# A change to a kernel

A Trainium2 kernel in Tile for eight cores. Each change is traced through the code before it is run; then its result is given, and at the end why.

## The inputs

From the reference program:

~~~python
kernel_name = 'mk_flamingo_gated_d1_seqx_r2_3557a7'
~~~

The reference program's inputs, by name, type and shape, before any split over the cores:

~~~text
x: bfloat16 [16, 512, 512]
ctx_1024: bfloat16 [16, 512, 512]
g_xattn: bfloat16 [1]
g_ffn: bfloat16 [1]
L0_xattn_Wq: bfloat16 [512, 1024]
L0_xattn_Wk: bfloat16 [512, 1024]
L0_xattn_Wv: bfloat16 [512, 1024]
L0_xattn_Wo: bfloat16 [1024, 512]
L0_ffn_W_r: bfloat16 [512, 512]
L0_ffn_W_k: bfloat16 [512, 512]
L0_ffn_W_v: bfloat16 [512, 512]
L0_ffn_mu_r: bfloat16 [512]
L0_ffn_mu_k: bfloat16 [512]
~~~

## The kernel

This version passes the check below.

~~~python
from concourse import mybir
import concourse.bass as bass
from concourse.libnrt import PhysicalAddress, get_dma_mask_from_physical, logical_to_physical_core_id
F32 = mybir.dt.float32
BF = mybir.dt.bfloat16
I32 = mybir.dt.int32
AF = mybir.ActivationFunctionType
ALU = mybir.AluOpType
B = 2
S = 512
D = 512
H = 16
NP = 8
VW = 66
EPS = 1e-5
CLAMP = 60.0
def input_shard_spec():
    ax = ("core_a", "core_b", "hbm")
    return {"x": (ax, None, None), "ctx_1024": (ax, None, None)}
def kernel(tc, ins, outs):
    nc = tc.nc
    out = outs[0]
    x_d, c_d = ins["x"], ins["ctx_1024"]
    groups = [list(range(8))]
    with (
        tc.sbuf_pool(name="const", bufs=1) as cst,
        tc.sbuf_pool(name="work", bufs=2) as wk,
        tc.sbuf_pool(name="recv", bufs=1) as rp,
        tc.psum_pool(name="ps_s", bufs=2) as ps_s,
        tc.psum_pool(name="ps_m", bufs=2) as ps_m,
        tc.psum_pool(name="ps_o", bufs=1) as ps_o,
        tc.psum_pool(name="ps_t", bufs=1) as ps_t,
    ):
        x_sb = [cst.tile([128, 4, D], BF, name=f"x{b}") for b in range(B)]
        c_sb = [wk.tile([128, 4, D], BF, name="raw", bufs=3) for b in range(B)]
        wq = cst.tile([128, 4, 1024], BF, name="wq")
        wk_ = cst.tile([128, 4, 1024], BF, name="wk_")
        wv = cst.tile([128, 4, 1024], BF, name="wv")
        wo = cst.tile([128, 8, D], BF, name="wo")
        wfrT = cst.tile([128, 4, D], BF, name="wfrT")
        wfkT = cst.tile([128, 4, D], BF, name="wfkT")
        wfvT = cst.tile([128, 4, D], BF, name="wfvT")
        def load_act(dst, src, b, lo=0, hi=4):
            nc.sync.dma_start(out=dst[:, lo:hi, :],
                              in_=src[b].rearrange("(t p) d -> p t d", p=128)[:, lo:hi, :])
        def load_w(dst, name, lo=None, hi=None):
            src = ins[name].rearrange("(c p) n -> p c n", p=128)
            if lo is None:
                nc.sync.dma_start(out=dst[:], in_=src)
            else:
                nc.sync.dma_start(out=dst[:, :, lo:hi], in_=src[:, :, lo:hi])
        load_act(c_sb[0], c_d, 0, 0, 2)
        load_act(c_sb[0], c_d, 0, 2, 4)
        load_act(x_sb[0], x_d, 0)
        load_w(wk_, "L0_xattn_Wk", 0, 512)
        load_w(wq, "L0_xattn_Wq", 0, 512)
        load_w(wv, "L0_xattn_Wv", 0, 512)
        load_w(wk_, "L0_xattn_Wk", 512, 1024)
        load_w(wq, "L0_xattn_Wq", 512, 1024)
        load_w(wv, "L0_xattn_Wv", 512, 1024)
        mu = cst.tile([128, 2, 4], BF, name="mu")
        g_raw = cst.tile([128, 2], BF, name="g_raw")
        wfk = wk.tile([128, 4, D], BF, name="raw", bufs=3)
        load_w(wfk, "L0_ffn_W_k")
        load_act(c_sb[1], c_d, 1)
        load_act(x_sb[1], x_d, 1)
        load_w(wo, "L0_xattn_Wo")
        nc.sync.dma_start(out=mu[:, 0, :], in_=ins["L0_ffn_mu_r"].rearrange("(c p) -> p c", p=128))
        nc.sync.dma_start(out=mu[:, 1, :], in_=ins["L0_ffn_mu_k"].rearrange("(c p) -> p c", p=128))
        nc.sync.dma_start(out=g_raw[:, 0:1], in_=ins["g_xattn"][:].partition_broadcast(128))
        nc.sync.dma_start(out=g_raw[:, 1:2], in_=ins["g_ffn"][:].partition_broadcast(128))
        wfr = wk.tile([128, 4, D], BF, name="raw", bufs=3)
        load_w(wfr, "L0_ffn_W_r")
        wfv = wk.tile([128, 4, D], BF, name="raw", bufs=3)
        load_w(wfv, "L0_ffn_W_v")
        ident = cst.tile([128, 128], BF, name="ident")
        nc.gpsimd.memset(ident[:], 1.0)
        nc.gpsimd.affine_select(ident[:], ident[:], [[-1, 128]], ALU.is_equal, 0.0,
                                base=0, channel_multiplier=1)
        vaug = [cst.tile([128, 4, H, VW], BF, name=f"vaug{b}") for b in range(B)]
        nc.gpsimd.memset(vaug[0][:, :, :, 64:66], 1.0)
        band = cst.tile([128, 2, 384], BF, name="band")
        nc.gpsimd.memset(band[:], 8.0 * CLAMP)
        for lo, sgn in ((0, -1), (256, 1)):
            blk = band[:, :, lo:lo + 128]
            nc.gpsimd.affine_select(blk, blk, [[0, 2], [sgn, 128]], ALU.is_ge, -16384.0,
                                    base=0, channel_multiplier=-sgn)
        nc.gpsimd.memset(vaug[1][:, :, :, 64:66], 1.0)
        every = [rp.tile([128, 7, D], BF, name=f"every{i}") for i in range(4)]
        for e in every:
            nc.gpsimd.memset(e[:].rearrange("p r d -> p (r d)").bitcast(F32), 0.0)
        muf = cst.tile([128, 2, 4], F32, name="muf")
        mub = cst.tile([128, 4, 128], BF, name="mub")
        gt = cst.tile([128, 2], F32, name="gt")
        rcs = cst.tile([128, 32, 4], F32, name="rcs")
        def small_consts():
            nc.vector.tensor_copy(muf[:], mu[:])
            nc.gpsimd.tensor_copy(mub[:], mu[:, 1, :].unsqueeze(2).to_broadcast([128, 4, 128]))
            nc.scalar.activation(gt[:], g_raw[:], AF.Tanh)
            nc.vector.tensor_scalar(gt[:, 1:2], gt[:, 1:2], 0.5, None, ALU.mult)
        def rstd_of(eng, var, n):
            v = wk.tile([128, n], F32, name=f"nv{n}")
            eng.tensor_scalar(v[:], var, EPS, None, ALU.add)
            y = wk.tile([128, n], F32, name=f"ny{n}", bufs=4)
            yi = y[:].bitcast(I32)
            eng.tensor_scalar(yi, v[:].bitcast(I32), -0.5, float(0x5F3759DF), ALU.mult, ALU.add)
            q = wk.tile([128, n], F32, name=f"nq{n}")
            for _ in range(2):
                eng.tensor_tensor(q[:], y[:], y[:], ALU.mult)
                eng.tensor_tensor(q[:], q[:], v[:], ALU.mult)
                eng.tensor_scalar(q[:], q[:], -0.5, 1.5, ALU.mult, ALU.add)
                eng.tensor_tensor(y[:], y[:], q[:], ALU.mult)
            return y
        def transpose_block(dst, src, on_act=False):
            pt = ps_t.tile([128, 512], BF, name="pt")
            for c in range(4):
                nc.tensor.transpose(pt[:, c * 128:(c + 1) * 128], src[:, c * 128:(c + 1) * 128], ident[:])
            res = pt[:, 0:512].rearrange("p (c t) -> p c t", c=4)
            if on_act:
                nc.scalar.activation(dst, res, AF.Copy)
            else:
                nc.vector.tensor_copy(dst, res)
        def stats(mv, src):
            st = wk.tile([128, 6], F32, name="st")
            nc.vector.bn_stats(st[:], src)
            nc.vector.bn_aggr(mv, st[:])
        cT = [None] * B
        xnT = [None] * B
        def prep_c(b, ts, on_act):
            if cT[b] is None:
                cT[b] = wk.tile([128, 4, S], BF, name="cT")
            for t in ts:
                transpose_block(cT[b][:, :, t * 128:(t + 1) * 128], c_sb[b][:, t, :], on_act)
        mv4 = {}
        def prep_x_stats(b, eng):
            mv = wk.tile([128, 4, 2], F32, name="mv4")
            for t in range(4):
                stats(mv[:, t, :], x_sb[b][:, t, :])
            mv4[b] = (mv, rstd_of(eng, mv[:, :, 1], 4))
        def prep_x(b, ts):
            if xnT[b] is None:
                xnT[b] = wk.tile([128, 4, S], BF, name="xnT")
            mv, rs = mv4[b]
            for t in ts:
                xn = wk.tile([128, D], BF, name="xn", bufs=2)
                nc.vector.tensor_scalar(xn[:], x_sb[b][:, t, :], mv[:, t, 0:1], rs[:, t:t + 1],
                                        ALU.subtract, ALU.mult)
                transpose_block(xnT[b][:, :, t * 128:(t + 1) * 128], xn[:], on_act=t % 2 == 1)
        def transpose_weight(raw, dst):
            for t in range(4):
                transpose_block(dst[:, :, t * 128:(t + 1) * 128], raw[:, t, :], on_act=t % 2 == 1)
        def proj_v(b, t, n):
            pm = ps_m.tile([128, 512], F32, name="pm")
            for c in range(4):
                nc.tensor.matmul(pm[:], lhsT=cT[b][:, c, t * 128:(t + 1) * 128],
                                 rhs=wv[:, c, n * 512:(n + 1) * 512], start=c == 0, stop=c == 3)
            nc.scalar.activation(vaug[b][:, t, n * 8:(n + 1) * 8, 0:64],
                                 pm[:].rearrange("p (h d) -> p h d", h=8), AF.Copy)
        kT, qT = {}, {}
        def proj(dst, nm, w, src, b, p):
            pm = ps_m.tile([128, 512], F32, name="pm")
            for c in range(4):
                nc.tensor.matmul(pm[:], lhsT=w[:, c, p * 128:(p + 1) * 128], rhs=src[b][:, c, :],
                                 start=c == 0, stop=c == 3)
            t = wk.tile([128, S], BF, name=nm, bufs=12)
            nc.scalar.activation(t[:], pm[:], AF.Copy)
            dst[b, p] = t
        def proj_k(b, p):
            proj(kT, "kT", wk_, cT, b, p)
        def proj_q(b, p):
            proj(qT, "qT", wq, xnT, b, p)
        def kblocks(i):
            return [j for j in (i - 1, i, i + 1) if 0 <= j < 4]
        def scores(b, i, p):
            js = kblocks(i)
            w = 128 * len(js)
            k, q = kT[b, p], qT[b, p]
            sp = ps_s.tile([128, 2, 512], F32, name="sp")
            for n, j in enumerate(js):
                for h in range(2):
                    nc.tensor.matmul(sp[:, h, n * 128:(n + 1) * 128],
                                     lhsT=k[64 * h:64 * h + 64, j * 128:(j + 1) * 128],
                                     rhs=q[64 * h:64 * h + 64, i * 128:(i + 1) * 128], start=True, stop=True)
            sc = wk.tile([128, 2, 384], F32, name="sc", bufs=3)
            off = 128 if i == 0 else 0
            nc.vector.scalar_tensor_tensor(sc[:, :, 0:w], sp[:, :, 0:w], -8.0 * CLAMP,
                                           band[:, :, off:off + w], ALU.max, ALU.min)
            return sc
        def expo(b, i, p, sc):
            w = 128 * len(kblocks(i))
            PT = wk.tile([128, 2, 384], BF, name="PT", bufs=4)
            nc.scalar.activation(PT[:, :, 0:w], sc[:, :, 0:w], AF.Exp, scale=0.125)
            return PT
        ons, pos, ots = {}, {}, {}
        def attend(b, i, p, PT):
            js = kblocks(i)
            r = b * 4 + i
            if p == 0:
                ons[r] = wk.tile([128, 1024], BF, name="on", bufs=2)
            if p % 2 == 0:
                pos[r] = ps_o.tile([128, 4, 65], F32, name="po")
            po = pos[r]
            for h in range(2):
                for n, j in enumerate(js):
                    nc.tensor.matmul(po[:, 2 * (p % 2) + h, :], lhsT=PT[:, h, n * 128:(n + 1) * 128],
                                     rhs=vaug[b][:, j, 2 * p + h, 0:65],
                                     start=n == 0, stop=n == len(js) - 1)
            if p % 2:
                rc = rcs[:, r * 4 + p // 2, :].unsqueeze(2)
                nc.vector.reciprocal(rc, po[:, :, 64:65])
                g = p // 2
                nc.vector.tensor_tensor(ons[r][:, g * 256:(g + 1) * 256].rearrange("p (h d) -> p h d", h=4),
                                        po[:, :, 0:64], rc.to_broadcast([128, 4, 64]), ALU.mult)
        def flip_on(r, half):
            if half == 0:
                ots[r] = wk.tile([128, 8, 128], BF, name="ot", bufs=2)
            transpose_block(ots[r][:, 4 * half:4 * half + 4, :], ons[r][:, 512 * half:512 * half + 512])
        x1s = {}
        x2T = {}
        mixed, kss, sgs = {}, {}, {}
        def out_proj(b, t):
            r = b * 4 + t
            pm = ps_m.tile([128, 512], F32, name="pm")
            for p in range(NP):
                nc.tensor.matmul(pm[:], lhsT=ots[r][:, p, :], rhs=wo[:, p, :],
                                 start=p == 0, stop=p == NP - 1)
            pms[r] = pm
        pms, xns = {}, {}
        def norm2(b, t):
            r = b * 4 + t
            x1 = wk.tile([128, D], F32, name="x1", bufs=3)
            nc.vector.scalar_tensor_tensor(x1[:], pms.pop(r)[:], gt[:, 0:1], x_sb[b][:, t, :], ALU.mult, ALU.add)
            x1s[r] = x1
            st = wk.tile([128, 6], F32, name="st")
            nc.vector.bn_stats(st[:], x1[:])
            mv = wk.tile([128, 2], F32, name="mv1", bufs=4)
            nc.vector.bn_aggr(mv[:], st[:])
            rs = rstd_of(nc.gpsimd, mv[:, 1:2], 1)
            nb = wk.tile([128, 1], F32, name="nb", bufs=4)
            nc.gpsimd.tensor_tensor(nb[:], mv[:, 0:1], rs[:], ALU.mult)
            nc.gpsimd.tensor_scalar(nb[:], nb[:], -1.0, None, ALU.mult)
            xns[r] = (rs, nb)
        def apply2(b, t):
            r = b * 4 + t
            rs, nb = xns[r]
            xn = wk.tile([128, D], BF, name="xn", bufs=2)
            nc.scalar.activation(xn[:], x1s[r][:], AF.Identity, bias=nb[:], scale=rs[:])
            xns[r] = xn
        def turn(b, t):
            r = b * 4 + t
            x2 = wk.tile([128, 4, 130], BF, name="x2T", bufs=3)
            if t == 0:
                nc.gpsimd.memset(x2[:, :, 0:2], 0.0)
            else:
                nc.gpsimd.tensor_copy(x2[:, :, 0:2], x2T[r - 1][:, :, 128:130])
            transpose_block(x2[:, :, 2:130], xns.pop(r)[:], on_act=True)
            x2T[r] = x2
        def mix(b, t):
            r = b * 4 + t
            cur = x2T[r][:, :, 2:130]
            prv = x2T[r][:, :, 1:129]
            df = wk.tile([128, 4, 128], BF, name="df", bufs=2)
            nc.vector.tensor_tensor(df[:], cur, prv, ALU.subtract)
            xr = wk.tile([128, 4, 128], BF, name="xr", bufs=2)
            xk = wk.tile([128, 4, 128], BF, name="xk", bufs=2)
            nc.vector.tensor_tensor(xk[:], df[:], mub[:], ALU.mult)
            nc.vector.tensor_tensor(xk[:], xk[:], prv, ALU.add)
            for c in range(4):
                nc.gpsimd.tensor_scalar(xr[:, c, :], df[:, c, :], muf[:, 0, c:c + 1], None, ALU.mult)
            nc.gpsimd.tensor_tensor(xr[:], xr[:], prv, ALU.add)
            mixed[r] = (xr, xk)
        def ffn_k(b, t):
            xr, xk = mixed[b * 4 + t]
            pk = ps_m.tile([128, 512], F32, name="pm")
            for n in range(4):
                for c in range(4):
                    nc.tensor.matmul(pk[:, n * 128:(n + 1) * 128], lhsT=wfkT[:, c, n * 128:(n + 1) * 128],
                                     rhs=xk[:, c, :], start=c == 0, stop=c == 3)
            ka = wk.tile([128, 512], F32, name="ka", bufs=1)
            nc.scalar.activation(ka[:], pk[:], AF.Relu)
            ks = wk.tile([128, 512], BF, name="ks")
            nc.scalar.activation(ks[:], ka[:], AF.Square)
            kss[b * 4 + t] = ks
        def ffn_r(b, t):
            xr, xk = mixed[b * 4 + t]
            pr = ps_m.tile([128, 512], F32, name="pm")
            for c in range(4):
                nc.tensor.matmul(pr[:], lhsT=xr[:, c, :], rhs=wfrT[:, c, :], start=c == 0, stop=c == 3)
            sg = wk.tile([128, D], F32, name="sg")
            nc.scalar.activation(sg[:], pr[:], AF.Tanh, scale=0.5)
            sgs[b * 4 + t] = sg
        def ffn_v(b, t):
            ks = kss.pop(b * 4 + t)
            pv = ps_m.tile([128, 512], F32, name="pm")
            for c in range(4):
                nc.tensor.matmul(pv[:], lhsT=ks[:, c * 128:(c + 1) * 128], rhs=wfvT[:, c, :], start=c == 0, stop=c == 3)
            pms[b * 4 + t] = pv
        def finish(b, t):
            sg, pv = sgs.pop(b * 4 + t), pms.pop(b * 4 + t)
            nc.vector.scalar_tensor_tensor(sg[:], sg[:], 1.0, pv[:], ALU.add, ALU.mult)
            y = wk.tile([128, D], BF, name="y")
            nc.vector.scalar_tensor_tensor(y[:], sg[:], gt[:, 1:2], x1s[b * 4 + t][:], ALU.mult, ALU.add)
            return y
        outv = out.rearrange("(r b) s d -> b s r d", r=8)
        def gather(cc, b, t, y):
            rows = slice(t * 128, (t + 1) * 128)
            nc.sync.dma_start(out=outv[b, rows, 0, :], in_=y[:])
            for arm in tc.SwitchCoreId([mybir.EngineType.Pool], n=256):
                first = arm.logical - arm.logical % 8
                phys = [logical_to_physical_core_id(first + r, arm.node_id_4, trn_type="TRN2") for r in range(8)]
                masks = [get_dma_mask_from_physical(p, phys[0]) for p in phys]
                r = arm.logical % 8
                if r:
                    to = PhysicalAddress.from_phys(phys[0])
                    cc.remote_dma(every[t][:, r - 1, :], y[:], remote_sem=cc.sems[t], pid=to.pnc,
                                  routing_id=to.rid, dma_engine_mask=masks[r])
                else:
                    if t == 0:
                        cc.wait_entry_barrier(synchronizes=[e[:] for e in every])
                    inc = sum(bin(m).count("1") for m in masks[1:])
                    cc.wait_inc(cc.sems[t], inc, acquire=[every[t][:]])
            nc.sync.dma_start(out=outv[b, rows, 1:8, :], in_=every[t][:])
        def gathers():
            for b in range(B):
                with tc.collective(replica_groups=groups, shared_outs=[e[:] for e in every], sems=4,
                                   stream=f"post{b}") as cc:
                    for t in range(4):
                        yield
                        gather(cc, b, t, finish(b, t))
            yield
        gath = gathers()
        next(gath)
        NU = 64
        units = [(r // 4, r % 4, p) for r in range(8) for p in range(NP)]
        A, Z = {}, {}
        def put(where, n, *fs):
            where.setdefault(n, []).extend(fs)
        L = lambda f, *a: (lambda: f(*a))
        for p in range(1, NP):
            put(Z, p - 1, L(proj_k, 0, p), L(proj_q, 0, p))
        put(Z, 0, L(proj_v, 0, 0, 0))
        put(Z, 1, L(proj_v, 0, 1, 0))
        put(Z, 3, L(proj_v, 0, 0, 1))
        put(Z, 4, L(proj_v, 0, 1, 1))
        put(Z, 5, small_consts, L(prep_x_stats, 1, nc.gpsimd))
        for k, f in enumerate((L(proj_v, 0, 2, 0), L(prep_c, 1, (0, 1), True), L(prep_x, 1, (0,)),
                               L(proj_v, 0, 2, 1), L(prep_c, 1, (2, 3), True), L(transpose_weight, wfk, wfkT),
                               L(proj_v, 0, 3, 0), L(transpose_weight, wfr, wfrT), L(proj_v, 0, 3, 1),
                               L(transpose_weight, wfv, wfvT), L(prep_x, 1, (1,)), L(prep_x, 1, (2,)),
                               L(prep_x, 1, (3,)))):
            put(Z, 7 + k, f)
        for p in range(NP):
            put(Z, 21 + 2 * p, L(proj_k, 1, p))
            put(Z, 22 + 2 * p, L(proj_q, 1, p))
        put(Z, 31, L(proj_v, 1, 0, 0))
        put(Z, 32, L(proj_v, 1, 1, 0))
        put(Z, 36, L(proj_v, 1, 0, 1))
        put(Z, 37, L(proj_v, 1, 1, 1))
        put(Z, 39, L(proj_v, 1, 2, 0))
        put(Z, 41, L(proj_v, 1, 2, 1))
        put(Z, 46, L(proj_v, 1, 3, 0))
        put(Z, 48, L(proj_v, 1, 3, 1))
        for r in range(8):
            b, t = r // 4, r % 4
            n = 8 * r
            for off, f in ((6, L(flip_on, r, 0)), (10, L(flip_on, r, 1)), (11, L(out_proj, b, t)),
                           (12, L(norm2, b, t)), (13, L(apply2, b, t)), (14, L(turn, b, t)),
                           (15, L(mix, b, t)), (16, L(ffn_k, b, t)), (17, L(ffn_r, b, t)),
                           (18, L(ffn_v, b, t)), (19, lambda: next(gath))):
                put(A, n + off, f)
        E = mybir.EngineType
        with tc.manual_schedule(engines={E.PE, E.Activation, E.DVE, E.Pool}):
            prep_c(0, range(4), True)
            prep_x_stats(0, nc.vector)
            proj_k(0, 0)
            prep_x(0, range(4))
            proj_q(0, 0)
            scs, PTs = {}, {}
            for n in range(max(A) + 1):
                if 1 <= n <= NU:
                    PTs[n - 1] = expo(*units[n - 1], scs.pop(n - 1))
                if n < NU:
                    scs[n] = scores(*units[n])
                for f in A.get(n, ()):
                    f()
                if 2 <= n < NU + 2:
                    attend(*units[n - 2], PTs.pop(n - 2))
                for f in Z.get(n, ()):
                    f()
~~~

## The check

Each version is built for the chip and then run in the instruction-level simulator with its race detector on. The run must end, and the outputs must be finite and agree with the reference within bounds. A version can fail by a data race, a semaphore race, a deadlock, NaN or inf, wrong values, a read of memory that it has not written, or a refusal by the build. The simulator fills memory that was never written with NaN and refuses most reads of bytes that still belong to an earlier tile. Tile gives a tile its slot at its first write; tiles of one tag take their slots in the order in which the code first writes them, while other ready work may be reordered; a deadlock over slots is found when the kernel is built. The race detector takes semaphore waits and drains, with what follows from them, as order. Queue order serves between TensorE's matmuls and transposes, except in the row-tile case below; on another engine it does not order a compute instruction's write after an earlier compute instruction's read, whatever the distance. It also counts as data races, when nothing orders them, two engines on one PSUM bank and 32-partition quadrant, reads included; two matmuls from different row tiles of one tiling mode into one bank and quadrant; and two Pool instructions in which different Q7 cores both read or both write the same 16 partitions, the cores being counted from each operand's start partition. A wait on an engine's compute instruction covers its earlier compute instructions. Most reads of SBUF or PSUM bytes last written under another tensor's name are refused, padding included.

## Change 1, to the kernel above

~~~diff
--- before.py
+++ after.py
@@ -51,7 +51,8 @@
                 nc.sync.dma_start(out=dst[:, :, lo:hi], in_=src[:, :, lo:hi])
         load_act(c_sb[0], c_d, 0, 0, 2)
         load_act(c_sb[0], c_d, 0, 2, 4)
-        load_act(x_sb[0], x_d, 0)
+        load_act(x_sb[0], x_d, 0, 0, 2)
+        load_act(x_sb[0], x_d, 0, 2, 4)
         load_w(wk_, "L0_xattn_Wk", 0, 512)
         load_w(wq, "L0_xattn_Wq", 0, 512)
         load_w(wv, "L0_xattn_Wv", 0, 512)
@@ -89,28 +90,28 @@
         every = [rp.tile([128, 7, D], BF, name=f"every{i}") for i in range(4)]
         for e in every:
             nc.gpsimd.memset(e[:].rearrange("p r d -> p (r d)").bitcast(F32), 0.0)
-        muf = cst.tile([128, 2, 4], F32, name="muf")
-        mub = cst.tile([128, 4, 128], BF, name="mub")
+        mub = cst.tile([128, 2, 4, 128], BF, name="mub")
         gt = cst.tile([128, 2], F32, name="gt")
         rcs = cst.tile([128, 32, 4], F32, name="rcs")
         def small_consts():
-            nc.vector.tensor_copy(muf[:], mu[:])
-            nc.gpsimd.tensor_copy(mub[:], mu[:, 1, :].unsqueeze(2).to_broadcast([128, 4, 128]))
+            nc.gpsimd.tensor_copy(mub[:], mu[:].unsqueeze(3).to_broadcast([128, 2, 4, 128]))
             nc.scalar.activation(gt[:], g_raw[:], AF.Tanh)
             nc.vector.tensor_scalar(gt[:, 1:2], gt[:, 1:2], 0.5, None, ALU.mult)
-        def rstd_of(eng, var, n):
-            v = wk.tile([128, n], F32, name=f"nv{n}")
-            eng.tensor_scalar(v[:], var, EPS, None, ALU.add)
+        def rstd_guess(var, n):
+            v = wk.tile([128, n], F32, name=f"nv{n}", bufs=3)
+            nc.vector.tensor_scalar(v[:], var, EPS, None, ALU.add)
             y = wk.tile([128, n], F32, name=f"ny{n}", bufs=4)
-            yi = y[:].bitcast(I32)
-            eng.tensor_scalar(yi, v[:].bitcast(I32), -0.5, float(0x5F3759DF), ALU.mult, ALU.add)
+            nc.vector.tensor_scalar(y[:].bitcast(I32), v[:].bitcast(I32), -0.5, float(0x5F3759DF), ALU.mult, ALU.add)
+            return v, y
+        def rstd_step(v, y, n):
             q = wk.tile([128, n], F32, name=f"nq{n}")
-            for _ in range(2):
-                eng.tensor_tensor(q[:], y[:], y[:], ALU.mult)
-                eng.tensor_tensor(q[:], q[:], v[:], ALU.mult)
-                eng.tensor_scalar(q[:], q[:], -0.5, 1.5, ALU.mult, ALU.add)
-                eng.tensor_tensor(y[:], y[:], q[:], ALU.mult)
-            return y
+            if n == 1:
+                nc.vector.scalar_tensor_tensor(q[:], y[:], y[:], v[:], ALU.mult, ALU.mult)
+            else:
+                nc.vector.tensor_tensor(q[:], y[:], y[:], ALU.mult)
+                nc.vector.tensor_tensor(q[:], q[:], v[:], ALU.mult)
+            nc.vector.tensor_scalar(q[:], q[:], -0.5, 1.5, ALU.mult, ALU.add)
+            nc.vector.tensor_tensor(y[:], y[:], q[:], ALU.mult)
         def transpose_block(dst, src, on_act=False):
             pt = ps_t.tile([128, 512], BF, name="pt")
             for c in range(4):
@@ -126,29 +127,48 @@
             nc.vector.bn_aggr(mv, st[:])
         cT = [None] * B
         xnT = [None] * B
-        def prep_c(b, ts, on_act):
+        def flip_many(dst, srcs, pt, act, dve):
+            for k, src in enumerate(srcs):
+                for c in range(4):
+                    o = k * 512 + c * 128
+                    nc.tensor.transpose(pt[:, o:o + 128], src[:, c * 128:(c + 1) * 128], ident[:])
+            res = pt.rearrange("p (t c q) -> p t c q", t=len(srcs), c=4)
+            out = dst.rearrange("p c (t q) -> p t c q", t=len(srcs))
+            for t in range(len(srcs)):
+                if t < act:
+                    nc.scalar.activation(out[:, t], res[:, t], AF.Copy)
+                else:
+                    nc.vector.tensor_copy(out[:, t], res[:, t])
+        def flip_pair(dst, srcs, act):
+            pt = ps_m.tile([128, 512], F32, name="pm")[:].bitcast(BF)
+            flip_many(dst, srcs, pt, act, 2 - act)
+        def prep_c(b, t):
             if cT[b] is None:
                 cT[b] = wk.tile([128, 4, S], BF, name="cT")
+            flip_pair(cT[b][:, :, t * 128:t * 128 + 256], [c_sb[b][:, t + k, :] for k in range(2)], 2)
+        mv4 = {}
+        def prep_x_stats(b, ts):
+            if b not in mv4:
+                mv4[b] = wk.tile([128, 4, 2], F32, name="mv4")
             for t in ts:
-                transpose_block(cT[b][:, :, t * 128:(t + 1) * 128], c_sb[b][:, t, :], on_act)
-        mv4 = {}
-        def prep_x_stats(b, eng):
-            mv = wk.tile([128, 4, 2], F32, name="mv4")
-            for t in range(4):
-                stats(mv[:, t, :], x_sb[b][:, t, :])
-            mv4[b] = (mv, rstd_of(eng, mv[:, :, 1], 4))
-        def prep_x(b, ts):
+                stats(mv4[b][:, t, :], x_sb[b][:, t, :])
+        def prep_x_rstd(b):
+            mv = mv4[b]
+            v, y = rstd_guess(mv[:, :, 1], 4)
+            rstd_step(v, y, 4)
+            rstd_step(v, y, 4)
+            mv4[b] = (mv, y)
+        def prep_x(b, t, act=1):
             if xnT[b] is None:
                 xnT[b] = wk.tile([128, 4, S], BF, name="xnT")
             mv, rs = mv4[b]
-            for t in ts:
-                xn = wk.tile([128, D], BF, name="xn", bufs=2)
-                nc.vector.tensor_scalar(xn[:], x_sb[b][:, t, :], mv[:, t, 0:1], rs[:, t:t + 1],
+            xn = wk.tile([128, 2, D], BF, name="xn2")
+            for k in range(2):
+                nc.vector.tensor_scalar(xn[:, k, :], x_sb[b][:, t + k, :], mv[:, t + k, 0:1], rs[:, t + k:t + k + 1],
                                         ALU.subtract, ALU.mult)
-                transpose_block(xnT[b][:, :, t * 128:(t + 1) * 128], xn[:], on_act=t % 2 == 1)
-        def transpose_weight(raw, dst):
-            for t in range(4):
-                transpose_block(dst[:, :, t * 128:(t + 1) * 128], raw[:, t, :], on_act=t % 2 == 1)
+            flip_pair(xnT[b][:, :, t * 128:t * 128 + 256], [xn[:, k, :] for k in range(2)], act)
+        def transpose_weight(raw, dst, t):
+            flip_pair(dst[:, :, t * 128:t * 128 + 256], [raw[:, t + k, :] for k in range(2)], 1)
         def proj_v(b, t, n):
             pm = ps_m.tile([128, 512], F32, name="pm")
             for c in range(4):
@@ -235,11 +255,20 @@
             nc.vector.bn_stats(st[:], x1[:])
             mv = wk.tile([128, 2], F32, name="mv1", bufs=4)
             nc.vector.bn_aggr(mv[:], st[:])
-            rs = rstd_of(nc.gpsimd, mv[:, 1:2], 1)
+            xns[r] = mv
+        def norm2b(b, t):
+            r = b * 4 + t
+            mv = xns[r]
+            v, y = rstd_guess(mv[:, 1:2], 1)
+            rstd_step(v, y, 1)
+            xns[r] = (mv, v, y)
+        def norm2c(b, t):
+            r = b * 4 + t
+            mv, v, y = xns[r]
+            rstd_step(v, y, 1)
             nb = wk.tile([128, 1], F32, name="nb", bufs=4)
-            nc.gpsimd.tensor_tensor(nb[:], mv[:, 0:1], rs[:], ALU.mult)
-            nc.gpsimd.tensor_scalar(nb[:], nb[:], -1.0, None, ALU.mult)
-            xns[r] = (rs, nb)
+            nc.vector.scalar_tensor_tensor(nb[:], mv[:, 0:1], -1.0, y[:], ALU.mult, ALU.mult)
+            xns[r] = (y, nb)
         def apply2(b, t):
             r = b * 4 + t
             rs, nb = xns[r]
@@ -248,11 +277,11 @@
             xns[r] = xn
         def turn(b, t):
             r = b * 4 + t
-            x2 = wk.tile([128, 4, 130], BF, name="x2T", bufs=3)
+            x2 = wk.tile([128, 4, 130], BF, name="x2T", bufs=2)
             if t == 0:
                 nc.gpsimd.memset(x2[:, :, 0:2], 0.0)
             else:
-                nc.gpsimd.tensor_copy(x2[:, :, 0:2], x2T[r - 1][:, :, 128:130])
+                nc.vector.tensor_copy(x2[:, :, 0:2], x2T[r - 1][:, :, 128:130])
             transpose_block(x2[:, :, 2:130], xns.pop(r)[:], on_act=True)
             x2T[r] = x2
         def mix(b, t):
@@ -263,10 +292,9 @@
             nc.vector.tensor_tensor(df[:], cur, prv, ALU.subtract)
             xr = wk.tile([128, 4, 128], BF, name="xr", bufs=2)
             xk = wk.tile([128, 4, 128], BF, name="xk", bufs=2)
-            nc.vector.tensor_tensor(xk[:], df[:], mub[:], ALU.mult)
+            nc.vector.tensor_tensor(xk[:], df[:], mub[:, 1], ALU.mult)
             nc.vector.tensor_tensor(xk[:], xk[:], prv, ALU.add)
-            for c in range(4):
-                nc.gpsimd.tensor_scalar(xr[:, c, :], df[:, c, :], muf[:, 0, c:c + 1], None, ALU.mult)
+            nc.gpsimd.tensor_tensor(xr[:], df[:], mub[:, 0], ALU.mult)
             nc.gpsimd.tensor_tensor(xr[:], xr[:], prv, ALU.add)
             mixed[r] = (xr, xk)
         def ffn_k(b, t):
@@ -322,10 +350,12 @@
             nc.sync.dma_start(out=outv[b, rows, 1:8, :], in_=every[t][:])
         def gathers():
             for b in range(B):
+                yield
                 with tc.collective(replica_groups=groups, shared_outs=[e[:] for e in every], sems=4,
                                    stream=f"post{b}") as cc:
                     for t in range(4):
-                        yield
+                        if t:
+                            yield
                         gather(cc, b, t, finish(b, t))
             yield
         gath = gathers()
@@ -337,18 +367,23 @@
             where.setdefault(n, []).extend(fs)
         L = lambda f, *a: (lambda: f(*a))
         for p in range(1, NP):
-            put(Z, p - 1, L(proj_k, 0, p), L(proj_q, 0, p))
+            put(Z, p - 1, L(proj_q, 0, p))
+        for p in range(4, NP):
+            put(Z, p - 2, L(proj_k, 0, p))
         put(Z, 0, L(proj_v, 0, 0, 0))
         put(Z, 1, L(proj_v, 0, 1, 0))
-        put(Z, 3, L(proj_v, 0, 0, 1))
-        put(Z, 4, L(proj_v, 0, 1, 1))
-        put(Z, 5, small_consts, L(prep_x_stats, 1, nc.gpsimd))
-        for k, f in enumerate((L(proj_v, 0, 2, 0), L(prep_c, 1, (0, 1), True), L(prep_x, 1, (0,)),
-                               L(proj_v, 0, 2, 1), L(prep_c, 1, (2, 3), True), L(transpose_weight, wfk, wfkT),
-                               L(proj_v, 0, 3, 0), L(transpose_weight, wfr, wfrT), L(proj_v, 0, 3, 1),
-                               L(transpose_weight, wfv, wfvT), L(prep_x, 1, (1,)), L(prep_x, 1, (2,)),
-                               L(prep_x, 1, (3,)))):
+        put(Z, 4, L(proj_v, 0, 0, 1))
+        put(Z, 5, L(proj_v, 0, 1, 1))
+        put(A, 4, L(prep_x_stats, 1, (0, 1)))
+        put(A, 5, L(prep_x_stats, 1, (2, 3)))
+        put(A, 6, small_consts, L(prep_x_rstd, 1))
+        for k, f in enumerate((L(proj_v, 0, 2, 0), L(prep_c, 1, 0), L(prep_x, 1, 0), L(proj_v, 0, 2, 1),
+                               L(prep_c, 1, 2), L(transpose_weight, wfk, wfkT, 0), L(proj_v, 0, 3, 0),
+                               L(transpose_weight, wfk, wfkT, 2), L(proj_v, 0, 3, 1),
+                               L(transpose_weight, wfr, wfrT, 0), L(transpose_weight, wfr, wfrT, 2),
+                               L(transpose_weight, wfv, wfvT, 0), L(prep_x, 1, 2))):
             put(Z, 7 + k, f)
+        put(A, 17, L(transpose_weight, wfv, wfvT, 2))
         for p in range(NP):
             put(Z, 21 + 2 * p, L(proj_k, 1, p))
             put(Z, 22 + 2 * p, L(proj_q, 1, p))
@@ -362,18 +397,25 @@
         put(Z, 48, L(proj_v, 1, 3, 1))
         for r in range(8):
             b, t = r // 4, r % 4
-            n = 8 * r
-            for off, f in ((6, L(flip_on, r, 0)), (10, L(flip_on, r, 1)), (11, L(out_proj, b, t)),
-                           (12, L(norm2, b, t)), (13, L(apply2, b, t)), (14, L(turn, b, t)),
-                           (15, L(mix, b, t)), (16, L(ffn_k, b, t)), (17, L(ffn_r, b, t)),
-                           (18, L(ffn_v, b, t)), (19, lambda: next(gath))):
-                put(A, n + off, f)
+            for w, off, f in ((A, 6, L(flip_on, r, 0)), (A, 10, L(flip_on, r, 1)), (A, 11, L(out_proj, b, t)),
+                              (A, 12, L(norm2, b, t)), (A, 13, L(norm2b, b, t)), (A, 14, L(norm2c, b, t)),
+                              (A, 15, L(apply2, b, t)), (Z, 15, L(turn, b, t)),
+                              (A, 16, L(mix, b, t)), (Z, 17, L(ffn_k, b, t)), (A, 18, L(ffn_r, b, t)),
+                              (A, 19, L(ffn_v, b, t)), (A, 20, lambda: next(gath))):
+                put(w, 8 * r + off, f)
         E = mybir.EngineType
         with tc.manual_schedule(engines={E.PE, E.Activation, E.DVE, E.Pool}):
-            prep_c(0, range(4), True)
-            prep_x_stats(0, nc.vector)
-            proj_k(0, 0)
-            prep_x(0, range(4))
+            cT[0] = wk.tile([128, 4, S], BF, name="cT")
+            pt = ps_s.tile([128, 2, 512], F32, name="sp")[:].rearrange("p a b -> p (a b)").bitcast(BF)
+            for t in (0, 2):
+                flip_many(cT[0][:, :, t * 128:t * 128 + 256], [c_sb[0][:, t + k, :] for k in range(2)],
+                          pt[:, t * 512:t * 512 + 1024], 2, 0)
+            prep_x_stats(0, range(4))
+            prep_x_rstd(0)
+            for p in range(4):
+                proj_k(0, p)
+            prep_x(0, 0)
+            prep_x(0, 2)
             proj_q(0, 0)
             scs, PTs = {}, {}
             for n in range(max(A) + 1):
~~~

### Trace

1. Hunks.
- The x0 load is split in two.
- `muf` is dropped, and `mub` becomes [128,2,4,128].
- `rstd_of` splits into `rstd_guess` and `rstd_step`, both on DVE.
- `flip_many` and `flip_pair` are new. `flip_pair` takes a `ps_m` tile, tag `pm`, viewed as BF.
- `prep_c`, `prep_x` and `transpose_weight` now go two blocks at a time through `pm` instead of `pt`.
- `norm2` splits into three.
- `x2T` goes from 3 bufs to 2, and its two-column carry moves to DVE.
- `xr` uses `mub[:, 0]` on Pool.
- The yields of `gathers` move.
- Prologue: c0 is flipped through an `sp` tile, and four `proj_k` come first.
- Schedule: per block, `ffn_v` moves from 18 to 19 and the gather from 19 to 20, while `out_proj` stays at 11.

2. x0 split. `dst[:, lo:hi, :]` covers 0:2 and 2:4, so all four blocks are written before `stats`. Nothing is left unwritten.

3. `mub` and `muf`. `mu[:].unsqueeze(3).to_broadcast([128, 2, 4, 128])` matches the new tile. It is written at A[6]; the first read is `mix` at A[16]. No printed line still reads `muf`. The Pool operands of `nc.gpsimd.tensor_tensor(xr[:], df[:], mub[:, 0], ALU.mult)` are all SBUF, each starting at partition 0, so each core stays on its own 16 partitions.

4. `rstd_step` with n == 1: `scalar_tensor_tensor(q[:], y[:], y[:], v[:], ...)` has y as a [128,1] pointer scalar. q = y·y·v, then 1.5 − 0.5q, then y·q: the same Newton step as before, done once in `norm2b` and once in `norm2c`. `nb` = mean·(−1)·y. The values agree with the old ones.

5. `flip_many` indices. A `pm` tile of 512 F32 is 2048 bytes, or 1024 BF: one bank. For k=1, c=3, o = 512+384 = 896, ending at 1024. `res` is (t=2, c=4, q=128) and `out[:, t]` is [128,4,128], so shapes match. Each transpose writes 128 adjacent 2-byte elements from an even start; the Trainium skill's page "PSUM — Partial Sum Buffer" says such pairs land at their own addresses. In the prologue the `sp` view is 2048 BF, with t=0 in 0:1024 and t=2 in 1024:2048, one bank each.

6. With act=1, ACT reads the first half of the bank and DVE the second. Is that a bank conflict? The same page counts read against read as a collision. Here both are accesses to one tile, and Tile orders any same-bank pair of two engines within a tensor, so this costs time, not correctness.

7. Weights and stats. `wfkT` is filled at Z[12] and Z[14] and read by `ffn_k` at Z[17]. `wfrT` is filled at Z[16] and Z[17], read at A[18]. `wfvT` is filled at A[17] and Z[18], read at A[19]. `mv4[1]` is complete at A[5], its rstd at A[6], its first use at Z[9]. All come before their reads.

8. `x2T` with 2 bufs. Block r writes at Z[8r+15]. The tile it replaces, r−2, was last read by `mix` r−2 at A[8r] and by the carry in `turn` r−1 at Z[8r+7]. Both are earlier. `x1` for r is read by `finish` at A[8r+20]; with 3 bufs it is not short.

9. `gathers`. The initial `next(gath)` stops at the yield before `with`. At A[20] the collective opens and `finish(0,0)` runs, then it stops at t=1. Calls at 28, 36 and 44 do t=1..3; the fourth then leaves the context and stops at b=1's yield. A[52] opens the second. Eight calls give eight gathers.

10. Now the `pm` slots: `tc.psum_pool(name="ps_m", bufs=2)`, unchanged. Two users keep a tile past their own call: `out_proj` (`pms[r] = pm`, read by `norm2`) and `ffn_v` (`pms[b * 4 + t] = pv`, read by `finish`).
- Before: `ffn_v` r was held from 8r+18 to 8r+19, and A[8r+19] ran `finish` r ahead of `out_proj` r+1. Only one slot was held over a Z list.
- After, n=19: A[19] holds `ffn_v(0,0)` and then `out_proj(0,1)`. `finish(0,0)` and `norm2(0,1)` are both at A[20]. Both slots are therefore held through Z[19].

11. What does Z[19] take? The tuple numbered from `put(Z, 7 + k, f)` has k=0..12: `proj_v`, `prep_c`, `prep_x`, `proj_v`, `prep_c`, wfk, `proj_v`, wfk, `proj_v`, wfr, wfr, wfv, `prep_x(1, 2)`. So k=12 lands on n=19, and `prep_x(1, 2)` calls `flip_pair`, which takes a third `pm`. Its first write is a transpose that needs the slot of `pms[0]`. That slot is freed only by `finish(0,0)`, a DVE instruction written at n=20.

12. Could DVE reach `finish` first? In written order DVE has the two `tensor_scalar` for `xn2`, then `nc.vector.tensor_copy(out[:, t], res[:, t])` for t=1, which waits for the blocked transposes. After that come n=20's clamp of `sp`, needing PE `scores` behind the same transposes, and only then `finish`. PE waits for DVE's `finish`, and DVE waits for PE. The body is under `tc.manual_schedule(engines={E.PE, E.Activation, E.DVE, E.Pool})`, which names both engines; taken as keeping written order, the cycle closes.

13. Is it only one place? At n=27, A[27] holds `ffn_v(0,1)` and `out_proj(0,2)`, and Z[27] is `proj_k(1,3)` since 21+2·3=27, again a `pm`. DVE's clamp of `scores` 28 stands before `finish(0,1)` and waits behind it on PE. At n=35, `proj_k(1,7)` repeats this. At n=11, only `out_proj(0,0)` is held, so Z[11] `prep_c(1, 2)` finds a free slot.

14. Weighing. The arithmetic, shapes, PSUM views and first writes hold. The fault is that two `pm` tiles stay live over the Z list of n=19, where a third is asked for before either is released, with the releasing DVE instructions behind work that depends on the third. The one doubt is that a scheduler free to lift `finish` would escape; the manual schedule speaks against that. The forecast is a slot deadlock found at the build.

Verdict before the run: it deadlocks (chance of passing: 13 in 100).

### Result

The version deadlocked.

~~~text
concourse.bass_interp.DeadlockException: Deadlock detected!
Tile pm_993 (needed by I-994, InstMatmult from kernel.py::134) is waiting for a slot of tag 'pm' (without tag= or offset=, a tile's tag is its name) of pool 'ps_m' (bufs=2); all of that tag's slots are held by pm_968, pm_973.
If the tiles on a line above must be live at the same time, raise bufs= for their tag or give some of them another tag.
Core 0, ins I-995, InstMatmult from kernel.py::134 deadlocked waiting for instruction I-994, InstMatmult from kernel.py::134 to start in instruction I-995
Core 0, ins I-996, InstMatmult from kernel.py::134 deadlocked waiting for instruction I-995, InstMatmult from kernel.py::134 to start in instruction I-996
Core 0, ins I-998, InstMatmult from kernel.py::134 deadlocked waiting for instruction I-996, InstMatmult from kernels/tile_own_c
~~~

## Trying a fix

Steps 10 to 12 found it. Recounted from n=19, pm_968 is `ffn_v(0,0)`, pm_973 is `out_proj(0,1)`, and pm_993 with I-994 is the first transpose of `prep_x(1, 2)`. `finish` must precede `out_proj` again; that also mends step 13's n=27 and n=35.

~~~diff
--- before.py
+++ after.py
@@ -402,5 +402,5 @@
                               (A, 15, L(apply2, b, t)), (Z, 15, L(turn, b, t)),
                               (A, 16, L(mix, b, t)), (Z, 17, L(ffn_k, b, t)), (A, 18, L(ffn_r, b, t)),
-                              (A, 19, L(ffn_v, b, t)), (A, 20, lambda: next(gath))):
+                              (Z, 18, L(ffn_v, b, t)), (A, 19, lambda: next(gath))):
                 put(w, 8 * r + off, f)
         E = mybir.EngineType
~~~

`ffn_v` now comes last in Z[8r+18], after `wfv` or `proj_q`, and A[8r+19] runs `finish` r before `out_proj` r+1. So at most one `pm` stays held over any later request. `wfvT` is complete before its first read, and the eight gathers keep their order. PSUM stays at 8 banks. The remaining risk is a fault hidden behind the deadlock, such as in the collective now opened inside the manual schedule; the other slots recount cleanly. Chance of passing: 85 in 100.

The patched version passed the check.

The pass confirms that ordering `finish` before `out_proj` cures the slot cycle; the patched version was not run on a chip. "`finish` must precede `out_proj` again" is too strong: moving `prep_x(1, 2)` to Z[20], `proj_k(1,3)` to Z[28] and `proj_k(1,7)` to Z[36] would, by the count, serve too. The patch gives up the later places of `ffn_v` and the gather. No run tested n=27 or n=35 alone.

## Why change 1 failed

The rule comes from the message and the setting: a tile takes its slot at its first write, and with both slots of a tag in use a third tile waits for a release. The cycle closes where that release stands, in written order, behind work that needs the third tile. Before the change `next(gath)` stood ahead of `out_proj` in the same A list, so at most one `pm` tile was held over any Z list.

On a chip. The build stops while the instructions are being ordered, so no program exists and nothing reaches a chip.

The trace in hindsight. The forecast was right, by the real cause; steps 10 to 12 decided it. The list index k=12 giving n=19, the fill times of the weights, the `x2T` reuse and the eight gather calls all recount.

Step 11 is too narrow in saying that the transpose needs the slot of `pms[0]`, freed only by `finish(0,0)`: the message has it waiting for any slot of the tag, and `norm2(0,1)` would free the other one. That reader is also at n=20, behind `finish(0,0)` and the same clamp on DVE, so the cycle stands.

Step 12 took it that `tc.manual_schedule` keeps written order, without a printed line saying so; the deadlock bears that out. The further places of step 13 recount too, but the failing run did not reach them, since the first cycle stops the build. In the patched version `finish` precedes `out_proj` in both lists.

To carry over. When a hand-ordered schedule moves the reader of a PSUM tile to a later step, count for each step the tiles of that tag still unread and add those the step's remaining work first writes. Compare the sum with `bufs`, and where it is larger, check whether every reader that could release a slot stands, in written order, behind work that waits for the new tile, be it only through another engine's queue.
